# A change to a kernel

A Trainium2 kernel in raw Bass. Each change is traced through the code before it is run; then its result is given, and at the end why.

## The inputs

From the reference program:

~~~python
kernel_name = 'mk_gnn_resnorm_d2_gnn_r8_a479c0'
_drawn_inputs = setup_inputs
~~~

## The kernel

This version passes the check below. Parts that the changes do not touch are left out, as marked.

~~~python
import concourse.bass as bass
from concourse import mybir
from contextlib import ExitStack
F32 = mybir.dt.float32
F32R = mybir.dt.float32r
BF16 = mybir.dt.bfloat16
F16 = mybir.dt.float16
I16 = mybir.dt.int16
I32 = mybir.dt.int32
ALU = mybir.AluOpType
ACT = mybir.ActivationFunctionType
AX = mybir.AxisListType
P = 128
N = 1024
NB = N // P
# ... lines 16 to 18 left out
H = 8
E = 16384
ET = E // P
HALF = N // 2
# ... lines 23 to 32 left out
def split_products(nc, out, stationary, moving, first, last, grouped=True):
    (sh, sl), (mh, ml) = stationary, moving
    nc.tensor.matmul(out, sh, mh, start=first, stop=False, skip_group_check=not grouped)
    nc.tensor.matmul(out, sh, ml, start=False, stop=False, skip_group_check=not grouped)
    return nc.tensor.matmul(out, sl, mh, start=False, stop=last, skip_group_check=not grouped)
def gnn_resnorm(nc, x, src, dst, gat_w1, gat_a_src1, gat_a_dst1, gat_b1, gat_w2, gat_a_src2, gat_a_dst2, gat_b2,
                gcn_w1, gcn_b1, gcn_w2, gcn_b2, out):
    ctx = ExitStack()
    def sem(name):
        return nc.alloc_semaphore(name=name)
    with ctx:
        place = [SBUF_FROM]
        def sb(name, shape, dt, at=place):
            size = 2 if dt in (BF16, F16, I16) else 4
# ... lines 47 to 52 left out
        countT = sb("countT", [P, NB, N], I16)
# ... lines 54 to 66 left out
        banks = [psum[:, 512 * i:512 * (i + 1)] for i in range(8)]
# ... lines 68 to 75 left out
        def put(name, offset, shape, dt):
            size = 2 if dt in (BF16, F16, I16) else 4
            for n in shape[1:]:
                size *= n
            assert FREE + offset + size <= SBUF_TO, name
            return nc.alloc_sbuf_tensor_at(name, shape, dt, offset=FREE + offset)
        sxh = put("sxh", 0, [P, NB, D], F32R)
        sxl = put("sxl", 24576, [P, NB, D], F32R)
        cl = put("cl", 49152, [P, NB, HALF], F32R)
        ch = put("ch", 73792, [P, NB, HALF], F32R)
        x1 = put("x1", 139328, [P, NB, D], F32)
# ... lines 87 to 97 stand in the diff
    countT, ident, ones, ones_r = t["countT"], t["ident"], t["ones"], t["ones_r"]
    src_logit, src_logit02, dst_logit, bias1 = t["src_logit"], t["src_logit02"], t["dst_logit"], t["bias1"]
    dinv, gcn_bias1, many_i, a2_cols = t["dinv"], t["gcn_bias1"], t["many_i"], t["a2_cols"]
    logits_d, expo_d, dinv_d, mask_d, h2_d, h_d = (t[n] for n in ("logits_d", "expo_d", "dinv_d", "mask_d", "h2_d", "h_d"))
    x, gat_w1, gat_w2 = t["x"], t["gat_w1"], t["gat_w2"]
    logits2_d, x1_d = t["logits2_d"], t["x1_d"]
    x1, sxh, sxl, ch = t["x1"], t["sxh"], t["sxl"], t["ch"]
    xTh = put("xTh", 0, [P, FB, N], F32R)
# ... lines 106 to 114 left out
    a_bc = [put(f"a_bc{i}", 157696 + 4096 * i, [P, 2, CW], F32) for i in range(2)]
    staged = [put(f"staged{i}", 165888 + 2048 * i, [P, NB, P], BF16) for i in range(2)]
    lane_sums = put("lane_sums", 169984, [P, N], F32)
    ident_b = put("ident_b", 179200, [P, P], BF16)
    mask_late = put("mask_late", 174080, [P, 2, N], BF16)
    hot_key = [put("hot_key0", 86016, [P, SLOTS, NB * WD], BF16), put("hot_key1", 165888, [P, SLOTS, NB * WD], BF16)]
    hot_low = [put("hot_low0", 96256, [P, P, SLOTS], BF16), put("hot_low1", 176128, [P, P, SLOTS], BF16)]
    xr = put("xr", 102400, [P, NB, D], F32)
# ... lines 123 to 129 stand in the diff
    lane_i = put("lane_i", early + 9216, [P, NB * WD], I32)
    pair_i = put("pair_i", early + 11264, [NW, P], I32)
    win_i = put("win_i", early + 11776, [P, NW], I32)
    touchT = put("touchT", early + 12288, [NW, 2, P], F32)
    late = 184320
    key_f = put("key_f", late, [P, 2, P], F32)
    keyT = put("keyT", 182784, [P, 2 * P], F32)
# ... lines 137 to 144 stand in the diff
    range_i = put("range_i", late + 5376, [NW, 2], I32)
    small = 190464
    logit_parts = put("logit_parts", small, [P, NB, H, 2, 2], F32)
    logitT = put("logitT", small + 1024, [2 * NB, P], F32)
    dinvT = put("dinvT", small + 1536, [NB, P], F32)
    top = put("top", small + 2048, [P, HNB], F32)
    expo = put("expo", small + 2080, [P, 2, HNB], F32)
    deg = put("deg", small + 2176, [P, NB], F32)
# ... lines 153 to 196 left out
    moments = put("moments1", 100032, [P, NB, 2], F32)
    root = put("root1", 100096, [P, NB], F32)
    shift = put("shift1", 100128, [P, NB], F32)
    mask2 = put("mask2", 120832, [P, NB, N], BF16)
    a2_turned = [put("a2_turned0", 24576, [P, D], F32), put("a2_turned1", 12288, [P, D], F32)]
    turned = put("turned", 28672, [P, 2, HALF], F32)
    edges_in, rows_ready, const_g, const_v, const_c = (sem(n) for n in ("edges_in", "rows_ready", "const_g", "const_v", "const_c"))
    x_in = [sem(f"x_in{i}") for i in range(2)]
# ... lines 205 to 212 stand in the diff
    staged_done, staged_turned, deg_sum, mask_done = sem("staged_done"), sem("staged_turned"), sem("deg_sum"), sem("mask_done")
    mask_out = [sem(f"mask_out{i}") for i in range(2)]
    deg_step, root_done, dinv_done = sem("deg_step"), sem("root_done"), sem("dinv_done")
    dinvT_full, dinvT_done, dinv_out, many_full, many_done = (sem(n) for n in ("dinvT_full", "dinvT_done", "dinv_out", "many_full", "many_done"))
    w_in = [sem(f"w_in{i}") for i in range(2)]
    a_in = [sem(f"a_in{i}") for i in range(2)]
    w_hi, w0_lo, w_lo = sem("w_hi"), sem("w0_lo"), sem("w_lo")
    main_full, main_hi, main_lo, part_sum = sem("main_full"), sem("main_hi"), sem("main_lo"), sem("part_sum")
# ... lines 221 to 241 left out
    conv_sync, conv_gpsimd, conv_scalar, conv_vector, conv_tensor = graph_convolution(
        nc, put, banks, t, list(hot_ready + hot_free), agg_full, x1_normed, x1_out, sx_hi, sx_lo, bank_free, c_hi, c_loops)
# ... lines 244 to 250 left out
    def rest(c):
        return banks[3 * (c // 2) + 1][:, (c % 2) * REST:(c % 2 + 1) * REST]
    def row_parts(c):
        return ((0, 0, D),) if c % 2 == 0 else ((0, REST, CW), (CW, 0, REST))
    LOGITS2 = [(b, 0) for b in range(HNB)] + [(b, 1) for b in range(HNB)] + [(HNB, 0), (HNB + 1, 0), (HNB, 1), (HNB + 1, 1)] + \
              [(NB - 2, 0), (NB - 1, 0), (NB - 2, 1), (NB - 1, 1)]
    def logits2_by(b, k):
        return LOGITS2.index((b, k)) + 1
# ... lines 259 to 267 stand in the diff
    TURN_AT = {(4, 4): 0, (9, 2): 1, (10, 4): 2}
    TURNED_AT = {(4, 5): 0, (9, 3): 1, (10, 6): 2}
    SAVE_AT = {(4, 7): 0, (9, 5): 1, (11, 0): 2}
    SUMS_AT = [(5, 2), (5, 6), (6, 2), (6, 6)]
    DEG_PARTS = len(SUMS_AT)
    EXPONENTS_AT = [(7, 1), (8, 1), (10, 5)]
    def segments(q):
# ... lines 275 to 282 left out
            parts_before.append(parts_before[-1] + 2 * len(segments(q)))
    def mask_of(b):
        return mask[:, b, :] if b < HNB else mask_late[:, b % 2, :]
    def saved_steps(engine, g):
        q = ((g + 1) * P - 1) // CW
        for i in range(4):
            engine.wait_ge(h_saved[i], 16 * (2 * q + 2))
# ... lines 290 to 296 stand in the diff
            def load_weights(q):
                sp.dma_start(wr[q % 2][:, :, :], gat_w1[:, q * CW:(q + 1) * CW].rearrange("(f p) c -> p f c", p=P)).then_inc(w_in[q % 2], 16)
            def load_vectors(q):
                for k, name in enumerate(("gat_a_src1", "gat_a_dst1")):
                    sp.dma_start(a_bc[q % 2][:, k, :], t[name].rearrange("h c -> (h c)")[q * CW:(q + 1) * CW].partition_broadcast(P)).then_inc(a_in[q % 2], 16)
            def save_mask(b):
                sp.wait_ge(mask_done, 2 * b + 2)
# ... lines 304 to 330 left out
            sp.dma_start(edge_i[:, 0, :], t["src"].rearrange("(t p) -> t p", p=P)).then_inc(edges_in, 16)
            sp.dma_start(edge_i[:, 1, :], t["dst"].rearrange("(t p) -> t p", p=P)).then_inc(edges_in, 16)
# ... lines 333 to 339 left out
            for q in range(QN):
                for b in range(NB):
# ... lines 342 to 369 left out
                    if (q, b) == (5, 1):
                        sp.wait_ge(count_out, NW)
# ... lines 372 to 456 left out
            conv_sync(sp)
        @block.gpsimd
        def _(pool):
            nc.gpsimd.iota(lane_i[:, :], pattern=[[1, NB * WD]], base=0, channel_multiplier=0).then_inc(const_g, 1)
            nc.gpsimd.iota(pair_i[:, :], pattern=[[1, EP], [0, 2]], base=0, channel_multiplier=0).then_inc(const_g, 1)
            nc.gpsimd.iota(win_i[:, :], pattern=[[WD, NW]], base=0, channel_multiplier=0).then_inc(const_g, 1)
            nc.gpsimd.memset(ident[:, :], 0.0).then_inc(const_g, 1)
# ... lines 464 to 471 stand in the diff
                        pool.sem_clear(done)
                for b in (2 * (q - QM), 2 * (q - QM) + 1):
                    if 0 <= b < NB:
                        if b >= 2:
                            pool.wait_ge(staged_turned, b - 1)
                        nc.gpsimd.tensor_copy(staged[b % 2][:, :, :], countT[:, :, b * P:(b + 1) * P]).then_inc(staged_done, 1)
                i = (q + 1) % 2
                for f in range(FB):
                    pool.wait_ge(w_hi, FB * (q + 1) + f + 1)
                    nc.gpsimd.tensor_tensor(wl[i][:, f, :], wr[i][:, f, :], wh[i][:, f, :].bitcast(F32), ALU.subtract).then_inc(w_lo, 1)
# ... lines 482 to 491 left out
        def _(act):
            def weights_high(q, f):
                act.wait_ge(w_in[q % 2], 16 * (q // 2 + 1))
                nc.scalar.copy(wh[q % 2][:, f, :], wr[q % 2][:, f, :]).then_inc(w_hi, 1)
            def x_high(g):
                act.wait_ge(x_turned, g + 1)
                nc.scalar.copy(xTh[:, g % FB, (g // FB) * HALF:(g // FB + 1) * HALF], x_bank(g)[:, :]).then_inc(x_hi, 1)
# ... lines 499 to 503 left out
            nc.scalar.copy(key16[:, 0:P], banks[5][:, 0:P]).then_inc(key_out, 1)
            act.wait_ge(cols_full, 1)
            nc.scalar.copy(ident_b[:, :], ident[:, :]).then_inc(cols_done, 1)
            nc.scalar.copy(bias1[:, :], banks[4][:, 0:H * FB]).then_inc(cols_done, 1)
            nc.scalar.copy(a2_cols[:, :, :], banks[4][:, 256:256 + 2 * FB].rearrange("p (k c) -> p c k", k=2)).then_inc(cols_done, 1)
            nc.scalar.copy(gcn_bias1[:, :], banks[4][:, 256 + 2 * FB:256 + 3 * FB]).then_inc(cols_done, 1)
            for g in range(FB):
                if g == 0:
                    act.wait_ge(key_made, 2)
                x_high(g)
            for f in range(FB):
# ... lines 515 to 521 stand in the diff
                    act.wait_ge(h_saved[n % 4], 16 * (n // 4))
                nc.scalar.copy(st[n % 4][:, :, 0, :], banks[n % 6][:, :].rearrange("p (g c) -> p g c", g=4)).then_inc(main_hi, 1)
            def exponentials(v, i):
                if i == 0:
                    act.wait_ge(expo_in, 16 * (v + 1))
                if v * NB + i >= 2:
                    act.wait_ge(p_full, v * NB + i - 1)
                h = v % H
                nc.scalar.activation(e1[:, i % 2, :], expo_bc[:, 0, :], ACT.Exp, bias=src_logit[:, h, i:i + 1])
                nc.scalar.activation(e2[:, i % 2, :], expo_bc[:, 1, :], ACT.Exp, bias=src_logit02[:, h, i:i + 1]).then_inc(e_done, 1)
            def weight_high(v, i):
# ... lines 533 to 537 left out
                nc.scalar.copy(ph[v % 2][:, i, :], pf[:, i % 2, :]).then_inc(p_hi, 1)
            for q in range(QN):
                for b in range(NB):
# ... lines 541 to 551 left out
                    if q * NB + b in COUNT_AFTER:
                        count_leaves(COUNT_AFTER[q * NB + b])
# ... lines 554 to 571 left out
                    if (q, b) == (10, 2):
                        act.wait_ge(dinvT_full, 1)
                        nc.scalar.copy(dinvT[:, :], banks[7][0:NB, 0:P]).then_inc(dinvT_done, 1)
            weight_high(0, NB - 1)
            def second_high(g):
# ... lines 577 to 581 left out
                nc.scalar.copy(w2h[:, g % 3, :], w2r[:, g % 3, :]).then_inc(w2_hi, 1)
# ... lines 583 to 594 left out
            def leave_direct(c):
                nc.scalar.copy(rows[c // 2][:, c % 2, 0:CW], direct(c)[:, :]).then_inc(rows_out, 1)
            def leave_turned():
                for j in range(2):
                    for i in range(2):
                        nc.scalar.copy(rows[i][:, :, CW + j * P:CW + (j + 1) * P],
                                       banks[1 + 3 * j][:, 2 * i * P:(2 * i + 2) * P].rearrange("p (c n) -> p c n", c=2)).then_inc(rows_out, 1)
            def leave_rest(i):
                act.wait_ge(rows_turned, 1)
                nc.scalar.copy(rows[i][:, :, CW:D], banks[1 + 3 * i][:, :].rearrange("p (c f) -> p c f", c=2)).then_inc(rows_out, 1)
            def sum_high(v):
# ... lines 606 to 610 left out
                nc.scalar.copy(psum_h[:, :], psum_rows[:, :]).then_inc(sum_hi, 1)
            def early_high(b):
                act.wait_ge(h2_in[b // 2], 16)
                nc.scalar.copy(gh[0][:, b, 0:D], h2r[:, b, :]).then_inc(g_hi, 1)
# ... lines 615 to 692 left out
            def late_high(c):
                for to, at, n in row_parts(c):
                    last = nc.scalar.copy(gh[1][:, c, to:to + n], block_rows(c)[:, at:at + n])
# ... lines 696 to 708 left out
            for j in range(2):
                nc.scalar.copy(turned[:, j, :], banks[1 + 3 * j][:, :]).then_inc(rows_out, 1)
# ... lines 711 to 719 left out
            for c in (2, 3):
                for to, at, n in row_parts(c):
                    last = nc.scalar.copy(h2_late[:, c - 2, to:to + n], block_rows(c)[:, at:at + n])
                last.then_inc(late_out, 1)
            act.wait_ge(top2_sum, NB + HNB)
            nc.scalar.copy(logit_row[1][:, :], banks[6][:, :]).then_inc(row_out, 1)
            act.wait_ge(expo2_step, 7)
            for half in range(2):
                for i in range(NB + 1):
                    if i < NB:
                        if half == 1 and i == 0:
                            for k in range(2):
                                act.wait_ge(expo2_full, 3 + k)
                                nc.scalar.copy(expo_row[:, k, :], banks[7 - k][:, :]).then_inc(row_out, 1)
                            act.wait_ge(row_out, 3)
                        exponentials2(half, i)
                    if half == 1 and i == NB:
                        act.wait_ge(agg_full, HNB)
                        for j in range(NB):
                            counts_high(nc, ch, countT, 0, j).then_inc(c_hi, 1)
                    if i >= 1:
# ... lines 741 to 743 left out
                        nc.scalar.copy(p2h[half][:, i - 1, :], pfb[:, (i - 1) % 2, :]).then_inc(p_hi, 1)
# ... lines 745 to 753 left out
        def _(dve):
            nc.vector.memset(zero_b[:, :], 0.0).then_inc(hot_free[0], SLOTS)
            nc.vector.memset(ones[:, :], 1.0).then_inc(const_c, 1)
            dve.wait_ge(const_c, 1)
            nc.vector.tensor_copy(ones_r[:, :], ones[:, :]).then_inc(hot_free[1], SLOTS)
            nc.vector.memset(unlinked[:, :], -NOT_LINKED).then_inc(const_c, 1)
            nc.vector.memset(minus_one[:, :], -1.0).then_inc(const_c, 1)
            dve.wait_ge(const_g, 3)
            nc.vector.tensor_copy(lane[:, :], lane_i[:, :]).then_inc(const_v, 1)
            nc.vector.tensor_copy(upto[:, :], pair_i[:, :]).then_inc(const_v, 1)
            nc.vector.tensor_copy(win_f[:, :], win_i[:, :]).then_inc(const_v, 1)
            dve.wait_ge(const_v, 3)
            nc.vector.tensor_scalar(upto_end[:, :], upto[:, :], -1.0, float(EP), ALU.mult, ALU.add).then_inc(const_v, 1)
            dve.wait_ge(const_v, 4)
# ... lines 768 to 775 stand in the diff
            dve.wait_ge(key_int, 3)
            nc.vector.tensor_tensor(parts_i[:, 0, 0, :], parts_i[:, 0, 0, :], parts_i[:, 0, 1, :], ALU.add).then_inc(key_int, 1)
            dve.wait_ge(key_int, 5)
            nc.vector.tensor_tensor(key_f[:, 0, :], parts_i[:, 0, 0, :], parts_i[:, 1, 0, :], ALU.add).then_inc(key_made, 1)
            nc.vector.tensor_reduce(span[:, 0:1], edge_i[:, 1, :], AX.X, ALU.min).then_inc(span_done, 1)
            nc.vector.tensor_reduce(span[:, 1:2], edge_i[:, 1, :], AX.X, ALU.max).then_inc(span_done, 1)
            dve.wait_ge(span_done, 2)
            nc.vector.tensor_scalar(touch[:, 0, :], win_f[:, :], span[:, 0:1], float(-WD), ALU.subtract, ALU.is_gt).then_inc(span_done, 1)
            nc.vector.tensor_scalar(touch[:, 1, :], win_f[:, :], span[:, 1:2], None, ALU.is_le).then_inc(span_done, 1)
# ... lines 785 to 787 left out
            nc.vector.tensor_copy(keyT[:, 0:P], banks[6][:, 0:P]).then_inc(low_out, 1)
            dve.wait_ge(touch_full, 1)
            dve.wait_ge(const_v, 5)
            nc.vector.tensor_tensor(touchT[:, 0, :], banks[7][0:NW, 0:P], upto_end[0:NW, :], ALU.mult).then_inc(range_done, 1)
            nc.vector.tensor_tensor(touchT[:, 1, :], banks[7][0:NW, 0:P], upto[0:NW, :], ALU.mult).then_inc(range_done, 1)
# ... lines 793 to 796 left out
            nc.vector.tensor_scalar(range_f[:, 0:1], range_f[:, 0:1], FIRM / 2 + 1.0, -1.0, ALU.max, ALU.mult).then_inc(range_done, 1)
            dve.wait_ge(range_done, 5)
            nc.vector.tensor_scalar(range_f[:, 2:3], range_f[:, 0:1], float(EP), None, ALU.add).then_inc(range_done, 1)
            dve.wait_ge(range_done, 6)
            nc.vector.tensor_scalar(range_f[:, 3:4], range_f[:, 1:2], range_f[:, 2:3], FIRM / 2 + 1.0, ALU.subtract, ALU.max).then_inc(range_done, 1)
            dve.wait_ge(range_done, 7)
            nc.vector.tensor_scalar(range_f[:, 2:3], range_f[:, 2:3], 2.0, None, ALU.mult).then_inc(range_done, 1)
            dve.wait_ge(range_done, 8)
            nc.vector.tensor_copy(range_i[:, :], range_f[:, 2:4]).then_inc(range_done, 1)
            def x_low(g):
# ... lines 807 to 832 stand in the diff
                dve.wait_ge(w_hi, f + 1)
                nc.vector.tensor_tensor(wl[0][:, f, :], wr[0][:, f, :], wh[0][:, f, :].bitcast(F32), ALU.subtract).then_inc(w0_lo, 1)
            dve.wait_ge(range_done, 9)
            dve.wait_ge(low_out, 1)
            dve.wait_ge(key_out, 1)
            dve.wait_ge(lanes_made, 1)
            def logit_parts_of(q, b):
# ... lines 840 to 860 left out
            def logits_turned(m, bank):
# ... lines 862 to 864 left out
                nc.vector.tensor_copy(logitT[:, :], bank[0:2 * NB, 0:P]).then_inc(logitT_done, 1)
            def exponents(v, to):
# ... lines 867 to 872 left out
                for c in range(HNB):
                    if v * HNB + c:
                        dve.wait_ge(top_sum, v * HNB + c)
                    nc.vector.tensor_tensor_reduce(out=to, in0=row_bc[:, :], in1=mask[:, c, :], scale=1.0, scalar=LOWEST,
                                                   op0=ALU.subtract, op1=ALU.max, accum_out=top[:, c:c + 1]).then_inc(top_sum, 1)
# ... lines 878 to 886 left out
                nc.vector.tensor_tensor(expo[:, 0, :], ad, top[:, :], ALU.subtract).then_inc(expo_step, 1)
                nc.vector.scalar_tensor_tensor(out=expo[:, 1, :], in0=ad, scalar=SLOPE, in1=top[:, :], op0=ALU.mult, op1=ALU.subtract).then_inc(expo_step, 1)
            def weights(v, i):
# ... lines 890 to 897 left out
                nc.vector.scalar_tensor_tensor(out=pf[:, i % 2, :], in0=e1[:, i % 2, :], scalar=1.0,
                                               in1=countT[:, i, half * HALF:(half + 1) * HALF], op0=ALU.min, op1=ALU.mult).then_inc(p_full, 1)
            def weight_low(v, i):
                dve.wait_ge(p_hi, v * NB + i + 1)
                nc.vector.tensor_tensor(pl[v % 2][:, i, :], pf[:, i % 2, :], ph[v % 2][:, i, :].bitcast(F32), ALU.subtract).then_inc(p_lo, 1)
# ... lines 903 to 913 left out
            def sum_low(v):
                dve.wait_ge(sum_hi, v + 1)
                nc.vector.tensor_tensor(psum_l[:, :], psum_rows[:, :], psum_h[:, :].bitcast(F32), ALU.subtract).then_inc(sum_lo, 1)
            def second_low(g):
                dve.wait_ge(w2_hi, g + 1)
                nc.vector.tensor_tensor(w2l[:, g % 3, :], w2r[:, g % 3, :], w2h[:, g % 3, :].bitcast(F32), ALU.subtract).then_inc(w2_lo, 1)
            def inverse(v, bank):
# ... lines 921 to 923 left out
                nc.vector.reciprocal(rden[:, :], bank[:, :]).then_inc(rden_done, 1)
            for q in range(QN):
                for b in range(NB):
                    n = q * NB + b
                    logit_parts_of(q, b)
                    nc.vector.tensor_tensor(st[n % 4][:, :, 1, :], banks[n % 6][:, :].rearrange("p (g c) -> p g c", g=4),
                                            st[n % 4][:, :, 0, :].bitcast(F32), ALU.subtract).then_inc(main_lo, 1)
                    if q % 3 == 2 and b == NB - 1 and q < QN - 1:
                        logits_of(q // 3)
# ... lines 933 to 944 stand in the diff
                        dve.wait_ge(count_out, NW)
                        ts = slice(SUMS_AT.index((q, b)) * N // DEG_PARTS, (SUMS_AT.index((q, b)) + 1) * N // DEG_PARTS)
                        nc.vector.tensor_reduce(lane_sums[:, ts], countT[:, :, ts].rearrange("p s n -> p n s"), AX.X, ALU.add).then_inc(deg_sum, 1)
                    if (q, b) == (9, 5):
                        dve.wait_ge(deg_sum, DEG_PARTS + 1)
                        nc.vector.tensor_scalar(deg[:, :], banks[7][:, 0:NB], 1.0, None, ALU.add).then_inc(deg_step, 1)
                        dve.wait_ge(deg_step, 1)
# ... lines 952 to 989 left out
            def head_low(g):
                dve.wait_ge(h_hi, g + 1)
                nc.vector.scalar_tensor_tensor(out=hl[:, g % 3, :], in0=he[:, g % 2, :], scalar=1.0, in1=hh[:, g % 3, :].bitcast(F32),
                                               op0=ALU.subtract, op1=ALU.subtract).then_inc(h_lo, 1)
# ... lines 994 to 1021 left out
            def row_low(b):
# ... lines 1023 to 1032 left out
                for to, at, n in parts:
                    last = nc.vector.tensor_tensor(gl[b // HNB][:, b % HNB, to:to + n], row[:, at:at + n],
                                                   gh[b // HNB][:, b % HNB, to:to + n].bitcast(F32), ALU.subtract)
                last.then_inc(g_lo, 1)
            def top_of_early(b):
# ... lines 1038 to 1043 left out
                nc.vector.tensor_tensor_reduce(out=junk2[b % 2][:, 0:HALF], in0=logit_row[0][:, :], in1=mask2[:, b, 0:HALF], scale=1.0, scalar=LOWEST,
                                               op0=ALU.subtract, op1=ALU.max, accum_out=top_early[:, b:b + 1]).then_inc(top2_sum, 1)
            def top_of_all(b):
# ... lines 1047 to 1056 left out
                nc.vector.tensor_tensor_reduce(out=junk2[b % 2][:, 0:HALF], in0=row, in1=mask2[:, b, HALF:N], scale=1.0, scalar=LOWEST,
                                               op0=ALU.subtract, op1=ALU.max, accum_out=top2[:, b:b + 1]).then_inc(top2_sum, 1)
            def exponents2(half):
# ... lines 1060 to 1070 left out
                nc.vector.tensor_tensor(expo2[:, half, 0, :], ad, top2[:, bs], ALU.subtract).then_inc(expo2_step, 1)
                nc.vector.scalar_tensor_tensor(out=expo2[:, half, 1, :], in0=ad, scalar=SLOPE, in1=top2[:, bs], op0=ALU.mult, op1=ALU.subtract).then_inc(expo2_step, 1)
# ... lines 1073 to 1187 left out
            def weights2(half, i):
# ... lines 1189 to 1196 left out
                nc.vector.scalar_tensor_tensor(out=pfb[:, i % 2, :], in0=e1b[:, i % 2, :], scalar=1.0,
                                               in1=countT[:, i, half * HALF:(half + 1) * HALF], op0=ALU.min, op1=ALU.mult).then_inc(p_full, 1)
            def weight_low2(half, i):
                dve.wait_ge(p_hi, LATER + half * NB + i + 1)
                nc.vector.tensor_tensor(p2l[half][:, i, :], pfb[:, i % 2, :], p2h[half][:, i, :].bitcast(F32), ALU.subtract).then_inc(p_lo, 1)
            def bank_out(b):
# ... lines 1203 to 1209 left out
                for i, bank in enumerate((left, right)):
                    cs = slice(i * HC, (i + 1) * HC)
                    nc.vector.scalar_tensor_tensor(out=x1[:, b, cs], in0=bank[:, 0:HC], scalar=rden2[:, b:b + 1], in1=x1[:, b, cs],
# ... lines 1213 to 1228 left out
            def scaled_low(b):
                dve.wait_ge(sx_hi, b + 1)
                nc.vector.scalar_tensor_tensor(out=sxl[:, b, :], in0=x1[:, b, :], scalar=dinv[:, b:b + 1], in1=sxh[:, b, :].bitcast(F32),
                                               op0=ALU.mult, op1=ALU.subtract).then_inc(sx_lo, 1)
# ... lines 1233 to 1277 left out
            for c in range(HNB):
                loops_high(nc, ch, countT, ident, 0, c).then_inc(c_loops, 1)
# ... lines 1280 to 1289 left out
        def _(pe):
# ... lines 1291 to 1295 left out
            nc.tensor.transpose(banks[7][0:NW, 0:P], touch[:, 0, :], ident[:, :]).then_inc(touch_full, 1)
# ... lines 1297 to 1302 left out
            def turn_x(g):
# ... lines 1304 to 1313 left out
                if g >= FB + 4:
                    pe.wait_ge(x_lo, g - 3)
                for j in range(4):
                    last = nc.tensor.matmul(x_bank(g)[:, j * P:(j + 1) * P], xr[:, 4 * half + j, f * P:(f + 1) * P], ident[:, :],
                                            start=(j == 0), stop=(j == 3), is_transpose=True, skip_group_check=True)
                last.then_inc(x_turned, 1)
            def count(w, pairs):
# ... lines 1321 to 1337 stand in the diff
            pe.wait_ge(x_lo, FB)
            pe.wait_ge(w_hi, FB)
            for q in range(QN):
                if q >= 1:
                    pe.wait_ge(w_lo, FB * q)
                for b in range(NB):
                    n = q * NB + b
                    if n == 4:
# ... lines 1346 to 1353 left out
                        for f in range(FB):
                            pe.wait_ge(w0_lo, f + 1)
                            last = nc.tensor.matmul(banks[0][:, :], xTh[:, f, bs], wl[0][:, f, :], start=False, stop=(f == FB - 1))
                    for f in range(FB) if n else ():
                        last = split_products(nc, banks[n % 6][:, :], (xTh[:, f, bs], xTl[:, f, bs]), (wh[q % 2][:, f, :], wl[q % 2][:, f, :]),
                                              f == 0, f == FB - 1)
                    last.then_inc(main_full, 1)
                    if n in X_AFTER:
                        for g in X_AFTER[n]:
                            turn_x(g)
                    if n + 1 in COUNT_AFTER:
                        w = COUNT_AFTER[n + 1]
                        pairs = pe.value_load(range_i[w:w + 1, 1:2], min_val=FIRM // 2 + 1, max_val=EP)
                    if n in COUNT_AFTER:
                        count(COUNT_AFTER[n], pairs)
                    if (q, b) in BLOCK_AT:
                        m = BLOCK_AT[(q, b)]
                        pe.wait_ge(staged_done, m + 1)
                        if m == 0:
                            pe.wait_ge(logitT_done, 1)
                        else:
                            pe.wait_ge(mask_done, 2 * m)
                        for s in range(NB):
                            last = nc.tensor.matmul(banks[6 + s // 4][:, (s % 4) * P:(s % 4 + 1) * P], staged[m % 2][:, s, :], ident_b[:, :],
                                                    start=True, stop=True)
# ... lines 1379 to 1385 left out
                    if (q, b) in TURN_AT:
                        m = TURN_AT[(q, b)]
                        pe.wait_ge(logit_sum, 3 * m + 3)
                        if m == 0:
                            pe.wait_ge(count_out, NW)
# ... lines 1391 to 1416 left out
            def project_turned(u, k):
# ... lines 1418 to 1420 left out
                first, final = u % H == 0 and k == 0, u % H == H - 1 and k == FB - 1
                if first and u:
                    pe.wait_ge(rows_out, 10)
                for j in range(2):
                    fs = slice(CW + j * P, CW + (j + 1) * P)
                    last = split_products(nc, banks[1 + 3 * j][:, :], (w2h[:, g % 3, fs], w2l[:, g % 3, fs]), (hh[:, g % 3, :], hl[:, g % 3, :]),
                                          first, final, grouped=False)
                if final:
                    last.then_inc(turn_full, 1)
            def project_direct(u, k, blocks):
                g = u * FB + k
                first, final = u % H == 0 and k == 0, u % H == H - 1 and k == FB - 1
                for c in blocks:
                    bs = slice(c * P, (c + 1) * P)
                    last = split_products(nc, direct(c)[:, :], (hh[:, g % 3, bs], hl[:, g % 3, bs]), (w2h[:, g % 3, 0:CW], w2l[:, g % 3, 0:CW]),
                                          first, final, grouped=False)
# ... lines 1437 to 1448 left out
            def sum_weights(v, bank):
                pe.wait_ge(sum_lo, v + 1)
                nc.tensor.matmul(bank[:, :], ones_r[:, :], psum_h[:, :], start=True, stop=False)
                nc.tensor.matmul(bank[:, :], ones_r[:, :], psum_l[:, :], start=False, stop=True).then_inc(den_full, 1)
# ... lines 1453 to 1495 left out
            def spread(bank, c, column):
                return nc.tensor.transpose(bank[:, c * P:(c + 1) * P], column.to_broadcast([P, P]), ident[:, :])
            def keep_clock(bank, n):
                for i in range(n):
                    nc.tensor.matmul(bank[:, :], gh[0][:, 0, 0:P], gh[0][:, 0, 0:HALF], start=True, stop=True, skip_group_check=True)
# ... lines 1501 to 1513 left out
            many_linked = pe.value_load(many_i[0:1, 0:1], min_val=0, max_val=N * NB)
# ... lines 1515 to 1557 left out
def normalise(nc, dve, row, stats, moments, root, n, added, step, root_done):
# ... lines 1559 to 1568 left out
    nc.vector.tensor_scalar(row, row, moments[:, 0:1], root, ALU.subtract, ALU.mult).then_inc(step, 1)
def counts_high(nc, high, countT, half, i):
    return nc.scalar.copy(high[:, i, :], countT[:, i, half * HALF:(half + 1) * HALF])
def loops_high(nc, high, countT, ident, half, c):
    i = half * HNB + c
    return nc.vector.tensor_tensor(high[:, i, c * P:(c + 1) * P], countT[:, i, i * P:(i + 1) * P], ident[:, :], ALU.add)
def counts_low(nc, dve, low, high, countT, ident, half, number, step, done):
    for i in range(NB):
        c = i - half * HNB
        loops = 0 <= c < HNB
        nc.vector.tensor_tensor(low[:, i, :], countT[:, i, half * HALF:(half + 1) * HALF], high[:, i, :].bitcast(F32),
                                ALU.subtract).then_inc(step if loops else done, 1)
# ... lines 1581 to 1584 left out
def graph_convolution(nc, put, banks, t, spare, x1_agg, x1_normed, x1_out, sx_hi, sx_lo, bank_free, ch_hi, ch_loops):
    countT, ident, dinv, gcn_bias1 = t["countT"], t["ident"], t["dinv"], t["gcn_bias1"]
# ... lines 1587 to 1658 left out
    def gpsimd(pool):
# ... lines 1660 to 1662 left out
        for i in range(NB):
            count = rows[:, i % HNB, 0:HALF]
            if i >= HNB:
                pool.wait_ge(c0_lo, i - HNB + 1)
            nc.gpsimd.tensor_copy(count, countT[:, i, 0:HALF]).then_inc(c0_step, 1)
            pool.wait_ge(c0_step, 2 * i + 1 if i < HNB else HNB + i + 1)
            low = nc.gpsimd.tensor_tensor(cl[:, i, :], count, ch[:, i, :].bitcast(F32), ALU.subtract)
# ... lines 1670 to 1680 left out
    def scalar(act):
        def chunk_high(g):
# ... lines 1683 to 1688 left out
            nc.scalar.copy(wh[:, g % PARTS, :], wr[:, g % RAW, :]).then_inc(w_hi, 1)
        for half in range(2):
            for f in range(FB):
# ... lines 1692 to 1694 left out
                nc.scalar.copy(yh[:, f, :], yf[:, f % 2, :]).then_inc(y_hi, 1)
# ... lines 1696 to 1704 left out
            if half == 0:
                act.wait_ge(c0_lo, NB)
                for i in range(NB):
                    counts_high(nc, ch, countT, 1, i).then_inc(c_hi, 1)
            for s in range(FB + PARTS, CH):
                chunk_high(half * CH + s)
            if half == 1:
                act.wait_ge(row_done[0], HNB)
                act.wait_ge(row_done[1], HNB)
                for b in range(HNB):
                    nc.scalar.copy(xh[:, b, :], rows[:, b, :]).then_inc(rows_hi, 1)
# ... lines 1716 to 1723 left out
        for i in range(NB):
            counts_high(nc, ch2, countT, 0, i).then_inc(c_hi, 1)
# ... lines 1726 to 1729 left out
    def vector(dve):
        def chunk_low(g):
# ... lines 1732 to 1734 left out
            nc.vector.tensor_tensor(wl[:, g % PARTS, :], wr[:, g % RAW, :], wh[:, g % PARTS, :].bitcast(F32), ALU.subtract).then_inc(w_lo, 1)
        for half in range(2):
            hs = slice(half * HALF, (half + 1) * HALF)
            for f in range(FB + 1):
# ... lines 1739 to 1748 left out
                if f >= 1:
                    dve.wait_ge(y_hi, half * FB + f)
                    nc.vector.tensor_tensor(yl[:, f - 1, :], yf[:, (f - 1) % 2, :], yh[:, f - 1, :].bitcast(F32), ALU.subtract).then_inc(y_lo, 1)
# ... lines 1752 to 1754 left out
            for k in range(FB):
                dve.wait_ge(h_out, half * FB + k + 1)
                nc.vector.tensor_tensor(hl[:, k, :], hf[:, k % 2, :], hh[:, k, :].bitcast(F32), ALU.subtract).then_inc(h_lo, 1)
                if k + PARTS < CH:
                    chunk_low(half * CH + k + PARTS)
            if half == 0:
                dve.wait_ge(c_hi, NB)
                for c in range(HNB):
                    loops_high(nc, ch, countT, ident, 1, c).then_inc(c_loops, 1)
                dve.wait_ge(c_loops, HNB)
                dve.wait_ge(c0_lo, NB)
                counts_low(nc, dve, cl, ch, countT, ident, 1, 0, c_step, c_lo)
            for s in range(FB + PARTS, CH):
                chunk_low(half * CH + s)
            if half == 1:
                for b in range(HNB):
                    dve.wait_ge(rows_hi, b + 1)
                    nc.vector.tensor_tensor(xl[:, b, :], rows[:, b, :], xh[:, b, :].bitcast(F32), ALU.subtract).then_inc(rows_lo, 1)
            for c in range(HNB):
# ... lines 1774 to 1776 left out
                else:
                    for i in range(2):
                        cs = slice(i * HC, (i + 1) * HC)
                        dve.wait_ge(rows_hi, HNB + 2 * c + i + 1)
                        nc.vector.scalar_tensor_tensor(out=xl[:, HNB + c, cs], in0=banks[2 * c + i][:, 0:HC], scalar=dinv[:, HNB + c:HNB + c + 1],
                                                       in1=xh[:, HNB + c, cs].bitcast(F32), op0=ALU.mult, op1=ALU.subtract).then_inc(rows_lo, 1)
        dve.wait_ge(c_hi, 2 * NB)
        for c in range(HNB):
            loops_high(nc, ch2, countT, ident, 0, c).then_inc(c_loops, 1)
        dve.wait_ge(c_loops, 2 * HNB)
        counts_low(nc, dve, cl2, ch2, countT, ident, 0, 1, c_step, c_lo)
# ... lines 1788 to 1813 left out
        for i in range(2):
            cs = slice(i * HC, (i + 1) * HC)
            nc.vector.tensor_scalar(x1[:, b, cs], x1[:, b, cs], moments[:, b, 0:1], root[:, b:b + 1], ALU.subtract, ALU.mult).then_inc(norm_step, 1)
    def tensor(pe, many):
        pe.wait_ge(ch_hi, NB)
        pe.wait_ge(ch_loops, HNB)
        for group in ((0, 1, 2, 3), (4, 5)):
            for b in range(NB):
# ... lines 1822 to 1824 left out
                for f in group:
# ... lines 1826 to 1828 left out
                    nc.tensor.matmul(banks[f][:, :], xh[:, b, fs], ch[:, b, :], start=(b == 0), stop=False, skip_group_check=True)
                    if b < NB - 1:
                        nc.tensor.matmul(banks[f][:, :], xl[:, b, fs], ch[:, b, :], start=False, stop=False, skip_group_check=True)
            with pe.If(many > 0):
                pe.wait_ge(c0_lo, NB)
                for f in group:
                    for b in range(NB):
                        nc.tensor.matmul(banks[f][:, :], xh[:, b, f * P:(f + 1) * P], cl[:, b, :], start=False, stop=False, skip_group_check=True)
            for f in group:
                nc.tensor.matmul(banks[f][:, :], xl[:, NB - 1, f * P:(f + 1) * P], ch[:, NB - 1, :], start=False, stop=True,
                                 skip_group_check=True).then_inc(y_full, 1)
        for half in range(2):
# ... lines 1841 to 1843 left out
            for f in range(FB) if half else ():
                bank = banks[f % 2]
# ... lines 1846 to 1850 left out
                for b in range(NB):
                    nc.tensor.matmul(bank[:, :], xh[:, b, fs], ch[:, b, :], start=(b == 0), stop=False)
                with pe.If(many > 0):
                    pe.wait_ge(c_lo, NB)
                    for b in range(NB):
                        nc.tensor.matmul(bank[:, :], xh[:, b, fs], cl[:, b, :], start=False, stop=False)
                for b in range(NB):
                    last = nc.tensor.matmul(bank[:, :], xl[:, b, fs], ch[:, b, :], start=False, stop=(b == NB - 1))
# ... lines 1859 to 1894 left out
        for n in range(NB):
# ... lines 1896 to 1906 left out
            for i, bank in enumerate(pair):
                cs = slice(i * HC, (i + 1) * HC)
                for s in range(NB):
                    if n == 0:
                        pe.wait_ge(rows_hi, s + 1 if s < HNB else HNB + 2 * (s - HNB) + 2)
                    nc.tensor.matmul(bank[:, 0:HC], high[:, s, bs], xh[:, s, cs], start=(s == 0), stop=False)
                with pe.If(many > 0):
                    pe.wait_ge(c_lo, NB * (1 + n // HNB))
                    for s in range(NB):
                        nc.tensor.matmul(bank[:, 0:HC], low[:, s, bs], xh[:, s, cs], start=False, stop=False)
                for s in range(NB):
                    if n == 0:
                        pe.wait_ge(rows_lo, s + 1 if s < HNB else HNB + 2 * (s - HNB) + 2)
                    last = nc.tensor.matmul(bank[:, 0:HC], high[:, s, bs], xl[:, s, cs], start=False, stop=(s == NB - 1))
# ... lines 1921 to 1941 left out
~~~

## The check

Each version is built for the chip and then run in the instruction-level simulator with its race detector on. The run must end, and the outputs must be finite and agree with the reference within bounds. A version can fail by a data race, a semaphore race, a deadlock, NaN or inf, wrong values, a read of memory that it has not written, or a refusal by the build. The simulator fills memory that was never written with NaN and refuses most reads of bytes that still belong to an earlier tile.

## Change 1, to the kernel above

~~~diff
--- before.py
+++ after.py
@@ -87,11 +87,11 @@
         graph_and_layers(nc, sem, put, psum, banks, locals())
 CW = 512
 QN = H * D // CW
-WD = 64
+WD = 32
 NW = N // WD
-TG = 8
-FIRM = 8
+FIRM = 4
 SLOTS = FIRM + 2
+HOT_SEMS = 16
 EP = ET // 2
 U = 2 * H
 def graph_and_layers(nc, sem, put, psum, banks, t):
@@ -123,7 +123,7 @@
     early = 24576
     edge_i = put("edge_i", early, [P, 2, P], I32)
     parts_i = put("parts_i", early + 1024, [P, 2, 2, P], I32)
-    lanes = put("lanes", 180224, [P, P, TG], I16)
+    lanes = put("lanes", 180224, [P, P, FIRM], I16)
     key16 = put("key16", 182272, [P, 2 * P], I16)
     rows_in = put("rows_in", early + 7168, [H * FB, P], F32)
     small_in = put("small_in", early + 7680, [FB, 3, P], F32)
@@ -137,8 +137,8 @@
     upto = put("upto", late + 2048, [NW, P], F32)
     upto_end = put("upto_end", late + 2560, [NW, P], F32)
     touch = put("touch", late + 3072, [P, 2, NW], F32)
-    win_f = put("win_f", late + 3200, [P, NW], F32)
-    lane = put("lane", late + 3264, [P, NB * WD], F16)
+    win_f = put("win_f", late + 3328, [P, NW], F32)
+    lane = put("lane", late + 3456, [P, NB * WD], F16)
     zero_b = put("zero_b", late + 4288, [P, 512], BF16)
     span = put("span", late + 5312, [P, 2], F32)
     range_f = put("range_f", late + 5344, [NW, 4], F32)
@@ -205,8 +205,9 @@
     key_int, key_made, keyT_full, low_out, key_out = (sem(n) for n in ("key_int", "key_made", "keyT_full", "low_out", "key_out"))
     span_done, touch_full, range_done = sem("span_done"), sem("touch_full"), sem("range_done")
     low_hot, lanes_made = sem("low_hot"), sem("lanes_made")
-    hot_ready = [sem(f"hot_ready{w}") for w in range(NW)]
-    hot_free = [sem(f"hot_free{w}") for w in range(NW)]
+    hot_ready = [sem(f"hot_ready{w}") for w in range(HOT_SEMS)]
+    hot_free = [sem(f"hot_free{w}") for w in range(HOT_SEMS)]
+    hot_cleared = sem("hot_cleared")
     count_full, count_out = sem("count_full"), sem("count_out")
     cols_full, cols_done = sem("cols_full"), sem("cols_done")
     x_turned, x_hi, x_lo = sem("x_turned"), sem("x_hi"), sem("x_lo")
@@ -259,9 +260,8 @@
     STEPS = QN * NB
     XG = 2 * FB
     X_AFTER = {0: range(FB, FB + 4), 1: range(FB + 4, XG)}
-    HOT_A = {2 * w + 1: w for w in range(NW)}
-    HOT_B = {2 * w + 2: w for w in range(NW)}
-    COUNT_AFTER = {2 * w + 4: w for w in range(NW)}
+    HOT_AT = {w + 1: w for w in range(NW)}
+    COUNT_AFTER = {w + 3: w for w in range(NW)}
     QM = 5
     BLOCK_AT = {(QM + b // 2, 1 + 4 * (b % 2)): b for b in range(NB)}
     MASK_AT = {(QM + b // 2, 3 + 4 * (b % 2)): b for b in range(NB)}
@@ -290,7 +290,7 @@
     def x_bank(g):
         return banks[g if g < FB else (6, 7, 4, 5, 6, 7)[g - FB]]
     def count_bank(w):
-        return banks[6 + w % 2]
+        return banks[6 + w % 2][:, 0:NB * WD]
     with nc.Block() as block:
         @block.sync
         def _(sp):
@@ -464,8 +464,13 @@
             pool.wait_ge(const_g, 4)
             nc.gpsimd.affine_select(out=ident[:, :], in_=ident[:, :], compare_op=ALU.not_equal, fill=1.0, base=0,
                                     pattern=[[-1, P]], channel_multiplier=1).then_inc(const_g, 1)
-            nc.gpsimd.iota(lanes[:, :, :], pattern=[[1, P], [0, TG]], base=0, channel_multiplier=0).then_inc(lanes_made, 1)
+            nc.gpsimd.iota(lanes[:, :, :], pattern=[[1, P], [0, FIRM]], base=0, channel_multiplier=0).then_inc(lanes_made, 1)
             for q in range(QN - 1):
+                if q in (2, 3):
+                    pool.wait_ge(count_out, 8 * (q - 1))
+                    for w in range(8 * (q - 2), 8 * (q - 1)):
+                        pool.sem_clear(hot_ready[w % HOT_SEMS]).then_inc(hot_cleared, 1)
+                        pool.sem_clear(hot_free[w % HOT_SEMS]).then_inc(hot_cleared, 1)
                 if q == QM:
                     pool.wait_ge(count_out, NW)
                     for done in hot_ready + hot_free:
@@ -515,7 +520,7 @@
                 weights_high(0, f)
             def count_leaves(w):
                 act.wait_ge(count_full, w + 1)
-                nc.scalar.copy(countT[:, :, w * WD:(w + 1) * WD], count_bank(w)[:, :].rearrange("p (s d) -> p s d", s=NB)).then_inc(count_out, 1)
+                nc.scalar.copy(countT[:, :, w * WD:(w + 1) * WD], count_bank(w).rearrange("p (s d) -> p s d", s=NB)).then_inc(count_out, 1)
             def main_high(n):
                 act.wait_ge(main_full, n + 1)
                 if n >= 4:
@@ -768,8 +773,8 @@
             nc.vector.tensor_scalar(upto[:, :], upto[:, :], 1.0, None, ALU.add).then_inc(const_v, 1)
             dve.wait_ge(edges_in, 32)
             nc.vector.tensor_scalar(parts_i[:, 1, 1, :], edge_i[:, 0, :], P - 1, None, ALU.bitwise_and).then_inc(key_int, 1)
-            nc.vector.tensor_scalar(parts_i[:, 0, 0, :], edge_i[:, 1, :], 6, 9, ALU.logical_shift_right, ALU.logical_shift_left).then_inc(key_int, 1)
-            nc.vector.tensor_scalar(parts_i[:, 0, 1, :], edge_i[:, 0, :], 7, 6, ALU.logical_shift_right, ALU.logical_shift_left).then_inc(key_int, 1)
+            nc.vector.tensor_scalar(parts_i[:, 0, 0, :], edge_i[:, 1, :], 5, 8, ALU.logical_shift_right, ALU.logical_shift_left).then_inc(key_int, 1)
+            nc.vector.tensor_scalar(parts_i[:, 0, 1, :], edge_i[:, 0, :], 7, 5, ALU.logical_shift_right, ALU.logical_shift_left).then_inc(key_int, 1)
             nc.vector.tensor_scalar(parts_i[:, 1, 0, :], edge_i[:, 1, :], WD - 1, None, ALU.bitwise_and).then_inc(key_int, 1)
             dve.wait_ge(key_int, 1)
             nc.vector.tensor_copy(key_f[:, 1, :], parts_i[:, 1, 1, :]).then_inc(key_made, 1)
@@ -807,26 +812,25 @@
                 dve.wait_ge(x_hi, g + 1)
                 ns = slice((g // FB) * HALF, (g // FB + 1) * HALF)
                 nc.vector.tensor_tensor(xTl[:, g % FB, ns], x_bank(g)[:, :], xTh[:, g % FB, ns].bitcast(F32), ALU.subtract).then_inc(x_lo, 1)
-            def hot_some(w, first, js):
-                for j in js:
-                    nc.vector.tensor_scalar(hot_key[w % 2][:, j, :], lane[:, :], keyT[:, bass.ds(first + j, 1)], float(-NB * WD * w),
-                                            ALU.subtract, ALU.is_equal).then_inc(hot_ready[w], 1)
-            def hot_begin(w, first):
+            def hot(w):
+                first = dve.value_load(range_i[w:w + 1, 0:1], min_val=0, max_val=ET - SLOTS)
+                pairs = dve.value_load(range_i[w:w + 1, 1:2], min_val=FIRM // 2 + 1, max_val=EP)
+                if w >= HOT_SEMS and w % 8 == 0:
+                    dve.wait_ge(hot_cleared, HOT_SEMS * (w // 8 - 1))
                 if w >= 2:
                     dve.wait_ge(count_full, w - 1)
                 nc.vector.tensor_tensor(hot_low[w % 2][:, :, 0:FIRM], lanes[:, :, :],
-                                        key16[:, bass.ds(first, FIRM)].unsqueeze(1).to_broadcast([P, P, FIRM]), ALU.is_equal).then_inc(hot_ready[w], 1)
-                hot_some(w, first, range(FIRM // 2))
-            def hot_end(w, first):
-                hot_some(w, first, range(FIRM // 2, FIRM))
-                pairs = dve.value_load(range_i[w:w + 1, 1:2], min_val=FIRM // 2 + 1, max_val=EP)
+                                        key16[:, bass.ds(first, FIRM)].unsqueeze(1).to_broadcast([P, P, FIRM]), ALU.is_equal).then_inc(hot_ready[w % HOT_SEMS], 1)
+                for j in range(FIRM):
+                    nc.vector.tensor_scalar(hot_key[w % 2][:, j, :], lane[:, :], keyT[:, bass.ds(first + j, 1)], float(-NB * WD * w),
+                                            ALU.subtract, ALU.is_equal).then_inc(hot_ready[w % HOT_SEMS], 1)
                 with dve.Fori(FIRM // 2, pairs) as q:
-                    dve.wait_ge(hot_free[w], q * 2 + 2)
+                    dve.wait_ge(hot_free[w % HOT_SEMS], q * 2 + 2)
                     nc.vector.tensor_tensor(hot_low[w % 2][:, :, FIRM:SLOTS], lanes[:, :, 0:2],
-                                            key16[:, bass.ds(q * 2 + first, 2)].unsqueeze(1).to_broadcast([P, P, 2]), ALU.is_equal).then_inc(hot_ready[w], 1)
+                                            key16[:, bass.ds(q * 2 + first, 2)].unsqueeze(1).to_broadcast([P, P, 2]), ALU.is_equal).then_inc(hot_ready[w % HOT_SEMS], 1)
                     for j in range(2):
                         nc.vector.tensor_scalar(hot_key[w % 2][:, FIRM + j, :], lane[:, :], keyT[:, bass.ds(q * 2 + first + j, 1)], float(-NB * WD * w),
-                                                ALU.subtract, ALU.is_equal).then_inc(hot_ready[w], 1)
+                                                ALU.subtract, ALU.is_equal).then_inc(hot_ready[w % HOT_SEMS], 1)
             for g in range(FB):
                 x_low(g)
             for f in range(FB):
@@ -933,12 +937,8 @@
                     if q == 0 and b in X_AFTER:
                         for g in X_AFTER[b]:
                             x_low(g)
-                    if n in HOT_B:
-                        hot_end(HOT_B[n], first)
-                    if n in HOT_A:
-                        w = HOT_A[n]
-                        first = dve.value_load(range_i[w:w + 1, 0:1], min_val=0, max_val=ET - SLOTS)
-                        hot_begin(w, first)
+                    if n in HOT_AT:
+                        hot(HOT_AT[n])
                     if (q, b) in TURNED_AT:
                         logits_turned(TURNED_AT[(q, b)], banks[6])
                     if (q, b) in SUMS_AT:
@@ -1321,17 +1321,19 @@
                 bank = count_bank(w)
                 if w >= 2:
                     pe.wait_ge(count_out, w - 1)
+                if HOT_SEMS <= w + 2 < NW and w % 8 == 6:
+                    pe.wait_ge(hot_cleared, HOT_SEMS * ((w + 2) // 8 - 1))
                 for j in range(FIRM):
-                    pe.wait_ge(hot_ready[w], j + 2)
-                    mm = nc.tensor.matmul(bank[:, :], hot_low[w % 2][:, :, j], hot_key[w % 2][:, j, :],
+                    pe.wait_ge(hot_ready[w % HOT_SEMS], j + 2)
+                    mm = nc.tensor.matmul(bank, hot_low[w % 2][:, :, j], hot_key[w % 2][:, j, :],
                                           start=(j == 0), stop=False, skip_group_check=True)
-                    if j == 0 and 2 <= w + 1 < NW:
-                        mm.then_inc(hot_free[w + 1], SLOTS)
+                    if j == 0 and w + 2 < NW:
+                        mm.then_inc(hot_free[(w + 2) % HOT_SEMS], SLOTS)
                 with pe.Fori(FIRM // 2, pairs) as q:
                     for j in range(2):
-                        pe.wait_ge(hot_ready[w], q * 3 + (j - 1))
-                        nc.tensor.matmul(bank[:, :], hot_low[w % 2][:, :, FIRM + j], hot_key[w % 2][:, FIRM + j, :],
-                                         start=False, stop=False, skip_group_check=True).then_inc(hot_free[w], 1)
+                        pe.wait_ge(hot_ready[w % HOT_SEMS], q * 3 + (j + 1))
+                        nc.tensor.matmul(bank, hot_low[w % 2][:, :, FIRM + j], hot_key[w % 2][:, FIRM + j, :],
+                                         start=False, stop=False, skip_group_check=True).then_inc(hot_free[w % HOT_SEMS], 1)
                 nc.tensor.matmul(bank[:, 0:P], zero_b[:, 0:P], zero_b[:, 0:P], start=False, stop=True, skip_group_check=True).then_inc(count_full, 1)
             for g in range(FB):
                 turn_x(g)
~~~

### Trace

1. The diff in order.
   - WD 64→32 (NW 16→32), FIRM 8→4 (SLOTS 10→6), new HOT_SEMS=16.
   - `lanes` becomes [P,P,4]. `win_f` and `lane` move.
   - hot_ready/hot_free stay at 16 each and are shared modulo 16. `hot_cleared` is new.
   - HOT_A/HOT_B merge into HOT_AT={w+1:w}. COUNT_AFTER becomes {w+3:w}.
   - `count_bank` is 256 columns wide.
   - Pool clears semaphores at q=2 and q=3.
   - Key shifts are 5/8 and 7/5.
   - `hot(w)` replaces hot_begin/hot_end.
   - `count` gets a wait on hot_cleared, modulo semaphores, hot_free two windows ahead, and a loop wait of `q*3+(j+1)`.

2. Space. `touch` is 2·32·4=256 B at late+3072, ending at 3328, where `win_f` starts. `win_f` takes 128 B to 3456. `lane` is 256·2=512 B to 3968, below `zero_b` at 4288. `win_i` is 128 B at 11776, ending before 12288. `lanes` shrinks to 1024 B. hot_key (3072 B) and hot_low (1536 B) shrink too. Nothing new overlaps.

3. Keys. (dst>>5)<<8 = 256·window, (src>>7)<<5 = 32·block, plus dst&31. The maximum is 31·256+255=8191. `lane` runs 0..255, and the offset `-NB*WD*w` is 256w. The rearrange into (s=8, d=32) matches. Correct.

4. Does the loop wait fit? Before the loop hot_ready holds 1+4=5. At q=2 the DVE adds 6, 7, 8, and PE waits for 2·3+1=7 and 8. At q=3 the DVE reaches 11 and PE waits for 10 and 11. hot_free starts at 6 and q=2 waits for 6. q=3 waits for 8, which PE's two increments supply. The counts fit, provided both loops have the same bound.

5. hot_free[(w+2)%16] rises at the first matmul of count(w), while slot w%2 is still in use. Can hot(w+2) overwrite it? `dve.wait_ge(count_full, w - 1)` in hot(w+2) means count_full≥w+1, so windows 0..w have ended. Closed. Windows 0 and 1 get SLOTS from the zero_b memset and the ones_r copy.

6. Semaphore reuse. Pool at q=2 waits count_out≥8, clears indices 0..7 (16 increments). At q=3 it waits for 16 and clears 8..15 (total 32). The DVE at w=16 waits for 16, at w=24 for 32. PE at w=14, just before it increments hot_free[0], waits for 16; at w=22 it waits for 32. The old users have ended: count_out follows count_full, which follows PE's last waits and the loop increments. The q=5 clear still waits for NW=32.

7. Can these waits form a cycle? count_out=8 comes from window 7 at n=10, before PE needs w_lo for q=3. count_out=16 comes from n=18, before PE needs w_lo for q=4 (n=32). PE w=14 is at n=17, and pool reaches its q=2 clear after the w_lo that PE already used for q=2. No cycle here.

8. The earlier start. count(0) moves from n=4 to n=3, on bank 6, last used by x_low(10). DVE issues x_low(10) and x_low(11) at n=1 before hot(0), and count(0) waits on hot_ready[0]. PE's value_load of range_i is now at n=2. turn_x(10) at n=1 waits `x_lo ≥ 7`, and x_low(6) follows the DVE's `wait_ge(range_done, 9)`. Ordered.

9. Which `pairs` does PE use? The untouched lines are `if n + 1 in COUNT_AFTER: w = COUNT_AFTER[n + 1]; pairs = pe.value_load(range_i[w:w + 1, 1:2], ...)` and, after them, `if n in COUNT_AFTER: count(COUNT_AFTER[n], pairs)`. Before the change, windows came every second step: n=3 loads window 0, n=4 counts it, and 5 is not a key. Now the keys are 3..34 without gaps. n=2 loads window 0. At n=3, 4 is a key, so `pairs` is overwritten with window 1's bound before count(0, pairs). Middle: n=18 loads window 16 and counts window 15. n=33 loads window 31 and counts window 30. n=34 loads nothing and counts window 31 with its own bound. So count(w) runs with pairs[w+1] for w=0..30.

10. The DVE uses its own: `pairs = dve.value_load(range_i[w:w + 1, 1:2], ...)` inside hot(w). The producer runs pairs[w] and the consumer pairs[w+1]. Take pairs[w]=3 and pairs[w+1]=4. The DVE ends at hot_ready=8, while PE at q=3 waits for 10. Nothing else increments that semaphore: its next user w+16 comes after count_full values PE has not yet given. PE hangs. With 4 against 3, the DVE's q=3 passes on hot_free=8, PE skips two tiles, and edges are lost from countT.

11. Do the bounds differ? They follow from dst through span, touch and range. Each bound covers tile pairs from the first to the last touched, at least FIRM/2+1=3. If each node has exactly 16 edges in dst order, a window covers four tiles and every bound is 3, so the mix-up is harmless. If dst is unsorted and random, nearly every window spans all 64 pairs, also harmless. If dst is sorted with varying degree, a window has about 512±22 edges. It sometimes touches six tiles from an odd tile, which takes four pairs. Skewed degrees make it certain. The input body is left out (only `_drawn_inputs = setup_inputs` stands), so this is not settled. Ranges per window with a dynamic tail suggest sorted edges with degree not fixed.

12. Does the longer DVE loop itself block? hot(w) with a second iteration waits for PE's count(w) at n=w+3 while DVE stands at n=w+1. PE needs main_lo only about six steps back for banks n%6, and hot_ready[w-1] is already issued. No cycle with equal bounds.

13. Weighing. Layout, keys, clears and counts hold. The fault is the stale order of value_load and count, giving PE the next window's loop bound. It matters only where adjacent windows differ. Then the window before a longer one hangs first; lost edges come first only if window 0 is itself longer than window 1. Forecast: a hang on irregular sorted edges, with a considerable chance of a pass if all bounds are equal.

Verdict before the run: it deadlocks (chance of passing: 42 in 100).

### Result

The version deadlocked.

~~~text
DeadlockException: Deadlock detected!
simulate(): machine quiescent with 12 timeline(s) still parked — deadlock:
  Core 0: ACT waits for PE, PE waits for ACT.
  The program has branches, so an instruction said to be still to come may never run.
  Core 0: ACT is stuck at I-1912 (TensorCopy, kernel.py:523): count_full (Sem150) is 9 and must be >= 10. PE I-11877 (Matmult, kernel.py:1337) would add 1, but comes 5 instructions after I-11870, where PE is stuck; 22 more instructions would add to it.
  Core 0: PE is stuck at I-11870 (Matmult, kernel.py:1335): hot_ready9 (Sem126) is 8 and must be >= 10. ACT I-4369 (TensorCopy, kernel.py:1717) would add 1, but comes 1600 instructions after I-1912, where ACT is stuck; 19 more instructions would add to it.
  Core 0: PL is stuck at I-1517 (TensorTensor, kernel.py:486): w_hi (Sem175) is 15 and must be 
~~~

## Trying a fix

Steps 9 and 10 found it. `count_full` at 9 puts PE in window 9; `hot_ready9` at 8 is that window's end with bound 3, while PE, holding window 10's larger bound, wants 10. The load must follow the count; only PE's shared `pairs` has this slip.

~~~diff
--- before.py
+++ after.py
@@ -1364,9 +1364,9 @@
                         for g in X_AFTER[n]:
                             turn_x(g)
+                    if n in COUNT_AFTER:
+                        count(COUNT_AFTER[n], pairs)
                     if n + 1 in COUNT_AFTER:
                         w = COUNT_AFTER[n + 1]
                         pairs = pe.value_load(range_i[w:w + 1, 1:2], min_val=FIRM // 2 + 1, max_val=EP)
-                    if n in COUNT_AFTER:
-                        count(COUNT_AFTER[n], pairs)
                     if (q, b) in BLOCK_AT:
                         m = BLOCK_AT[(q, b)]
~~~

At n=2 PE loads window 0; from n=3 it counts a window before loading the next, so both loops run to the same bound. No space or semaphore total changes. Windows after 9 have not been seen to run: the clears at q=2 and q=3 and the reuse from window 16 could hide a second fault. Their counts of 16 and 32 agree with the waits, so a pass is likely. Chance of passing: 86 in 100.

The patched version passed the check.

The pass confirms that the hang came from the wrong bound and that the clears and the reuse from window 16 hold in the simulator; the patched version was not run on a chip. The patch cures the fault and gives up no part of the change: each load still comes one step ahead of its count. Calling `pe.value_load` for window w just before `count(w, pairs)` would also do.

## Why change 1 failed

A loop bound loaded one step ahead must be used before the same name is loaded again; this rule comes from the code's own step order. In the kernel before the change, the keys `2 * w + 4` stood two steps apart, so no step both loaded a bound and counted a window.

A chip would be harmed too: by the code, PE would wait for increments that DVE never makes for that window.

The trace in hindsight. The forecast was right, and step 9 decided it.

Step 10: "Nothing else increments that semaphore" is false. `list(hot_ready + hot_free)` is handed to `graph_convolution`, and the message names ACT I-4369 as one that would add 1. It comes behind ACT's stuck instruction, so the hang stands.

Step 13: "lost edges come first only if window 0 is itself longer than window 1" is false. Bounds 4, 4, 3 lose edges at window 1 (not run).

Step 11 left open whether the bounds differ, because the input body is left out. The result settles that window 10's bound exceeds window 9's. Whether an earlier window lost edges is not shown; the patched version gives every window its own bound.

To carry over. When a schedule of steps is packed from every second step to every step, check each variable loaded one step ahead: its use for this step must come before the load for the next into the same name, and producer and consumer loops must take the same window's bound.
